# A change to a kernel

A Trainium2 kernel in raw Bass. Each change is traced through the code before it is run; then its result is given, and at the end why.

## The inputs

From the reference program:

~~~python
kernel_name = 'mk_flamingo_gated_d1_seqx_r4_2f8323'
~~~

The reference program's inputs, by name, type and shape:

~~~text
x: float32 [16, 128, 1024]
ctx_4096: float32 [16, 128, 1024]
g_xattn: float32 [1]
g_ffn: float32 [1]
L0_xattn_Wq: float32 [1024, 1024]
L0_xattn_bq: float32 [1024]
L0_xattn_Wk: float32 [1024, 1024]
L0_xattn_bk: float32 [1024]
L0_ffn_A_w: float32 [512, 1024]
L0_ffn_B_w: float32 [1024, 512]
L0_ffn_Wq_w: float32 [16, 1024]
L0_ffn_keys: float32 [64, 16]
~~~

## The kernel

This version passes the check below. Parts that the changes do not touch are left out, as marked.

~~~python
import concourse.bass as bass
from concourse import mybir
from contextlib import ExitStack
class SelfSync:
    def __init__(self, eng, sem):
        self.eng, self.sem, self.n = eng, sem, 0
    def restart(self):
        self.eng.sem_clear(self.sem)
        self.n = 0
    def done(self, ins):
        self.n += 1
        ins.then_inc(self.sem, 1)
        self.eng.wait_ge(self.sem, self.n)
def gated_xattn_moe(nc, x, x_t, ctx, ctx_t, smalls, ident_d, wq_d, wk_d, a_t, b_t, router_w, keys_t, out):
    f32, f32r, i32 = mybir.dt.float32, mybir.dt.float32r, mybir.dt.int32
    ALU, ACT, AX = mybir.AluOpType, mybir.ActivationFunctionType, mybir.AxisListType
    P = 128
    T, D = x.shape
    KD = D // P
    GT = 512
    NG = T // GT
    JB = GT // P
    NT = T // P
    H2 = D // 2
    NB = b_t.shape[0]
    KB = NB // P
    NE = keys_t.shape[1]
    RANK = NB // NE
    RD = keys_t.shape[0]
    ZC = NB // 2 + NE // 2
    SCALE = float(D) ** -0.5
    SCALING = 32 / 16
    EPS = 1e-5
    LOW = -3e38
    MAGIC = float(0x5F3759DF)
    x1_d = nc.dram_tensor("x1_scratch", (T, D), f32, kind="Internal").ap()
    ctx_mgr = ExitStack()
    with ctx_mgr:
        def sem(name):
            return ctx_mgr.enter_context(nc.semaphore(name))
        def persistent(name, shape, dt):
            return ctx_mgr.enter_context(nc.sbuf_tensor(name, shape, dt))
        class Region:
            def __init__(self):
                self.stack = ExitStack()
            def tensor(self, name, shape, dt):
                return self.stack.enter_context(nc.sbuf_tensor(name, shape, dt))
            def again(self):
                self.stack.close()
                self.stack = ExitStack()
        ident = persistent("ident", [P, P], f32)
        ones = persistent("ones", [P, P], f32)
        small = persistent("small", [P, 2 * KD + 2], f32)
        bq_c, bk_c = small[:, 0:KD], small[:, KD:2 * KD]
        tanh_g = persistent("tanh_g", [P, 2], f32)
        neg_mean_w = persistent("neg_mean_w", [P, KD], f32)
        bn = persistent("bn", [P, 12], f32)
        mv = persistent("mv", [P, 2], f32)
        uk = persistent("uk", [P, KD + 1], f32)
        kb_part = persistent("kb_part", [P, 1], f32)
        kb_junk = persistent("kb_junk", [P, KD], f32)
        c_cols = persistent("c_cols", [P, JB], f32)
        rs = persistent("rs", [P, 4, JB], f32)
        rstd = rs[:, 0, 0:1]
        mv2 = persistent("mv2", [P, JB, 2], f32)
        ln2 = persistent("ln2", [P, 2, NT], f32)
        row_max = persistent("row_max", [P, 1], f32)
        neg_max = persistent("neg_max", [P, 2], f32)
        row_sum = persistent("row_sum", [P, 2], f32)
        att_scale = persistent("att_scale", [P, 2], f32)
        top8 = persistent("top8", [P, 16], f32)
        neg_top = persistent("neg_top", [P, 1], f32)
        gate_sum = persistent("gate_sum", [P, 2], f32)
        gate_scale = persistent("gate_scale", [P, 4], f32)
        acc_u = persistent("acc_u", [P, D], f32)
        v_bc = persistent("v_bc", [P, D], f32)
        r_m = Region()
# ... lines 78 to 85 left out
        ct = r_3.tensor("ct", [P, 2, KD, GT], f32r)
        ct_raw = r_3.tensor("ct_raw", [P, KD, GT], f32)
# ... lines 88 to 90 left out
        xnt = r_3.tensor("xnt", [P, 2, KD, P], f32r)
# ... lines 92 to 96 left out
        logits = r_2.tensor("logits", [P, 2, P], f32)
# ... lines 98 to 113 left out
        art = r_m.tensor("art", [P, 2, KD, 2, ZC], f32r)
# ... lines 115 to 117 left out
        ps = ctx_mgr.enter_context(nc.psum_tensor("ps", [P, 8, 512], f32))
# ... lines 119 to 122 left out
        mean_done, wq_hi, wq_lo = sem("mean_done"), sem("wq_hi"), sem("wq_lo")
        wk_hi, wk_lo, wk_used = sem("wk_hi"), sem("wk_lo"), sem("wk_used")
        u_acc, v_acc = sem("u_acc"), sem("v_acc")
        mt_done, mt_hi, mt_lo = sem("mt_done"), sem("mt_hi"), sem("mt_lo")
        uv_ready, uv_done, uk_set, v_set = sem("uv_ready"), sem("uv_done"), sem("uk_set"), sem("v_set")
        ct_in = [sem(f"ct_in{i}") for i in range(2)]
        ct_hi, ct_lo = sem("ct_hi"), [sem(f"ct_lo{i}") for i in range(2)]
        g_done, g_set = sem("g_done"), sem("g_set")
        xt_in = sem("xt_in")
        x_in = [sem(f"x_in{i}") for i in range(JB)]
        c_in = [sem(f"c_in{i}") for i in range(JB)]
        c_done, sc_done, cb_set = sem("c_done"), sem("sc_done"), sem("cb_set")
        max_done, exp_done = sem("max_done"), sem("exp_done")
        at_done, at_hi, at_lo = sem("at_done"), sem("at_hi"), sem("at_lo")
        cn_hi, cn_lo = sem("cn_hi"), sem("cn_lo")
        att_done, x1_done, x1_stats = sem("att_done"), sem("x1_done"), sem("x1_stats")
        x1_st = [sem(f"x1_st{i}") for i in range(JB)]
        a_in = [sem(f"a_in{i}") for i in range(2)]
        b_in = [sem(f"b_in{i}") for i in range(2)]
        r_done, ar_hi, ar_lo, ar_pool, b_hi, b_lo = (
            sem(n) for n in ("r_done", "ar_hi", "ar_lo", "ar_pool", "b_hi", "b_lo"))
        POOL_A = (2, 5, 7)
        DVE_A = tuple(k for k in range(KD) if k not in POOL_A)
        x1_in = [sem(f"x1_in{i}") for i in range(4)]
        ln2_set, xn_set = sem("ln2_set"), sem("xn_set")
# ... lines 148 to 154 left out
        def wait_wk_used(eng, n):
            half, k = divmod(n, KD)
            if k == KD - 1:
                eng.wait_ge(mt_done, 8 * (half + 1))
            else:
                eng.wait_ge(wk_used, n - half + 1)
        def f(ap):
            return ap.bitcast(f32)
        @block.sync
        def _(sp):
            def load_wk(n):
                if n >= 2:
                    sp.wait_ge(wk_lo, n - 1)
                    sp.wait_ge(v_acc, n - 1)
                half, k = divmod(n, KD)
                sp.dma_start(wk_raw[:, n % 2, :], wk_d[k * P:(k + 1) * P, half * H2:(half + 1) * H2])\
                    .then_inc(wk_in[n % 2], 16)
# ... lines 172 to 183 left out
            def load_ct(g, h):
                sp.dma_start(ct_raw[:, h * 4:(h + 1) * 4, :],
                             ctx_t[h * H2:(h + 1) * H2, bass.ds(g * GT, GT)].rearrange("(k p) t -> p k t", p=P))\
                    .then_inc(ct_in[h], 16)
# ... lines 188 to 192 left out
            def load_xt(g):
                sp.dma_start(xt[:], x_t[:, bass.ds(g * GT, GT)].rearrange("(k p) t -> p k t", p=P))\
                    .then_inc(xt_in, 16)
            def load_c(g, j):
                sp.dma_start(c_nat[:, j, :], ctx[bass.ds(g * GT + j * P, P), :]).then_inc(c_in[j], 16)
            def load_x(g, j):
                sp.dma_start(x_nat[:, j, :], x[bass.ds(g * GT + j * P, P), :]).then_inc(x_in[j], 16)
            for j in range(JB):
                load_c(0, j)
            load_xt(0)
            sp.wait_ge(v_acc, 2 * KD)
            sp.dma_start(rw[:], router_w).then_inc(rk_in, 16)
            sp.dma_start(kt[:], keys_t).then_inc(rk_in, 16)
            for h in range(2):
                sp.wait_ge(ct_lo[h], 4)
                load_ct(1, h)
            for j in range(JB):
                load_x(0, j)
            def group(g, more_ct, between=None):
                if more_ct:
                    for h in range(2):
                        sp.wait_ge(ct_lo[h], g * 4 + 8)
                        load_ct(g + 2, h)
                sp.wait_ge(sc_done, g * JB + JB)
                load_xt(g + 1)
                for j in range(JB):
                    sp.wait_ge(cn_lo, g * JB + (j + 1))
                    load_c(g + 1, j)
                    if between and j == JB - 1:
                        between()
                    sp.wait_ge(x1_done, g * JB + (j + 1))
                    sp.dma_start(x1_d[bass.ds(g * GT + j * P, P), :], x_nat[:, j, :]).then_inc(x1_st[j], 16)
                    if j >= 1:
                        sp.wait_ge(x1_st[j - 1], g * 16 + 16)
                        sp.wait_ge(x1_stats, g * JB + j)
                        load_x(g + 1, j - 1)
                sp.wait_ge(x1_st[JB - 1], g * 16 + 16)
                sp.wait_ge(x1_stats, g * JB + JB)
                load_x(g + 1, JB - 1)
            def load_x1(t, slot):
                sp.dma_start(x1[slot][:], x1_d[bass.ds(t * P, P), :]).then_inc(x1_in[slot], 16)
            def load_first_weights():
                sp.wait_ge(g_done, NG * KD)
                for h in range(2):
                    if h == 1:
                        load_x1(0, 0)
                    sp.dma_start(at_raw[:, 4 * h:4 * h + 4, :],
                                 a_t[h * H2:(h + 1) * H2, :].rearrange("(k p) n -> p k n", p=P))\
                        .then_inc(a_in[h], 16)
                load_x1(1, 1)
# ... lines 243 to 251 left out
            def store_out(t, u):
                sp.wait_ge(fin_set, t + 1)
                sp.dma_start(out[bass.ds(t * P, P), :], x1[u][:]).then_inc(out_st[u], 16)
            def next_tile(t, u, n):
                sp.wait_ge(out_st[u], n)
                load_x1(t + 4, u)
            for j in range(JB):
                sp.wait_ge(x1_done, (NG - 1) * JB + j + 1)
                sp.dma_start(x1_d[(NG - 1) * GT + j * P:(NG - 1) * GT + (j + 1) * P, :], x_nat[:, j, :])\
                    .then_inc(x1_st[j], 16)
                store_out(j, j)
                next_tile(j, j, 16)
            for j in range(JB):
                sp.wait_ge(x1_st[j], 16 * NG)
            with sp.Fori(0, 2) as i:
                for w in range(4):
# ... lines 268 to 277 left out
        @block.gpsimd
        def _(pool):
            pool.memset(ones[:], 1.0).then_inc(ones_set, 1)
            def split_ct(g, k):
                pool.wait_ge(ct_hi, g * KD + (k + 1))
                nc.gpsimd.tensor_tensor(ct[:, 1, k, :], ct_raw[:, k, :], f(ct[:, 0, k, :]), ALU.subtract)\
                    .then_inc(ct_lo[1], 1)
            for n in range(2 * KD):
                pool.wait_ge(wk_hi, n + 1)
                nc.gpsimd.tensor_tensor(wk[:, n % 2, 1, :], wk_raw[:, n % 2, :], f(wk[:, n % 2, 0, :]),
                                        ALU.subtract).then_inc(wk_lo, 1)
                if n - (KD + 2) >= 4:
                    split_ct(0, n - (KD + 2))
            for k in (KD - 2, KD - 1):
                split_ct(0, k)
            def split_c(g, j):
                pool.wait_ge(cn_hi, g * JB + (j + 1))
                nc.gpsimd.tensor_tensor(cn[:, 1, :], c_nat[:, j, :], f(cn[:, 0, :]), ALU.subtract)\
                    .then_inc(cn_lo, 1)
            with pool.Fori(0, NG - 1) as g:
                for k in range(KD // 2, KD):
                    split_ct(g + 1, k)
                for j in range(JB):
                    split_c(g, j)
            for k in POOL_A:
                pool.wait_ge(ar_hi, k + 2)
                nc.gpsimd.tensor_tensor(art[:, 1, k, :, 0:NB // 2],
                                        at_raw[:, k, :].rearrange("p (c n) -> p c n", c=2),
                                        f(art[:, 0, k, :, 0:NB // 2]), ALU.subtract).then_inc(ar_pool, 1)
            split_c(NG - 1, 0)
            for k in range(KB):
                pool.wait_ge(b_hi, k + 1)
                nc.gpsimd.tensor_tensor(bt[:, 1, k, :], bt_raw[:, k, :], f(bt[:, 0, k, :]), ALU.subtract)\
                    .then_inc(b_lo, 1)
            for j in range(1, JB):
                split_c(NG - 1, j)
        @block.scalar
        def _(act):
# ... lines 316 to 319 left out
            def split_wk(n):
                act.wait_ge(wk_in[n % 2], 16 * (n // 2 + 1))
                if n >= 2:
                    wait_wk_used(act, n - 2)
                nc.scalar.activation(wk[:, n % 2, 0, :], wk_raw[:, n % 2, :], ACT.Copy).then_inc(wk_hi, 1)
            def evac_mt(p, b):
                act.wait_ge(mt_done, 8 * p + b + 1)
                nc.scalar.activation(mt[:, 0, 4 * p + b % 4, (b // 4) * H2:(b // 4 + 1) * H2], ps[:, b, :],
                                     ACT.Copy).then_inc(mt_hi, 1)
# ... lines 329 to 340 left out
            def split_ct(g, k):
                act.wait_ge(ct_in[k // 4], g * 16 + 16)
                nc.scalar.activation(ct[:, 0, k, :], ct_raw[:, k, :], ACT.Copy).then_inc(ct_hi, 1)
            for n in range(KD + 2, 2 * KD):
                split_wk(n)
# ... lines 346 to 350 left out
            def evac_g(g, i):
                act.wait_ge(g_done, g * KD + (i + 1))
                nc.scalar.activation(gbuf[:, i, :], ps[:, i % 2, :], ACT.Identity, bias=uk[:, i:i + 1])\
                    .then_inc(g_set, 1)
# ... lines 355 to 359 left out
            def exp(g, j):
                act.wait_ge(max_done, g * JB + (j + 1))
                nc.scalar.activation(probs[:, j % 2, :], logits[:, j % 2, :], ACT.Exp,
                                     bias=neg_max[:, j % 2:j % 2 + 1], scale=SCALE,
                                     accum_out=row_sum[:, j % 2:j % 2 + 1]).then_inc(exp_done, 1)
            def split_at(g, j):
                act.wait_ge(at_done, g * JB + (j + 1))
                nc.scalar.activation(at[:, 0, :], ps[:, 7, j * P:(j + 1) * P], ACT.Copy).then_inc(at_hi, 1)
            def split_c(g, j):
                act.wait_ge(c_in[j], g * 16 + 16)
                if j > 0:
                    act.wait_ge(att_done, g * JB + j)
                nc.scalar.activation(cn[:, 0, :], c_nat[:, j, :], ACT.Copy).then_inc(cn_hi, 1)
            def evac_c(g):
                act.wait_ge(sc_done, g * JB + JB)
                nc.scalar.activation(c_bc[:], ps[:, 4, :], ACT.Identity, bias=uk[:, KD:KD + 1]).then_inc(cb_set, 1)
# ... lines 376 to 390 left out
            def split_a(k):
                act.wait_ge(a_in[k // 4], 16)
                nc.scalar.activation(art[:, 0, k, :, 0:NB // 2], at_raw[:, k, :].rearrange("p (c n) -> p c n", c=2),
                                     ACT.Copy).then_inc(ar_hi, 1)
            def split_b(k):
                act.wait_ge(b_in[k // (KB // 2)], 16)
                nc.scalar.activation(bt[:, 0, k, :], bt_raw[:, k, :], ACT.Copy).then_inc(b_hi, 1)
            def normalize(t, u, n):
                act.wait_ge(x1_in[u], n)
                nc.scalar.activation(xn[:], x1[u][:], ACT.Identity, bias=ln2[:, 1, bass.ds(t, 1)],
                                     scale=ln2[:, 0, bass.ds(t, 1)]).then_inc(xn_set, 1)
            def split_xt(s):
                for h in range(2):
                    act.wait_ge(xt_done, s * 2 + (h + 1))
                    nc.scalar.activation(xnt[:, 0, 4 * h:4 * h + 4, :].rearrange("p k t -> p (k t)"),
                                         ps[:, 2 + h, :], ACT.Copy).then_inc(xt_hi, 1)
            def split_zt(s, to=zgt):
                act.wait_ge(zt_done, s + 1)
                nc.scalar.activation(to[:, 0, :, :].rearrange("p k t -> p (k t)"), ps[:, 4, :], ACT.Copy)\
                    .then_inc(zt_hi, 1)
            def exp_top(s):
                act.wait_ge(top_done, s + 1)
                nc.scalar.activation(sc[:, 3, :], sc[:, 0, :], ACT.Exp, bias=neg_top[:]).then_inc(e_done, 1)
# ... lines 414 to 418 left out
            for k in range(KD // 2):
                split_a(k)
            act.wait_ge(ln2_set, NG - 1)
            normalize(0, 0, 16)
            evac_c(last_g)
            for k in range(KD // 2, KD):
                if k == KD // 2 + 1:
                    split_xt(0)
                split_a(k)
            split_c(last_g, 0)
            normalize(1, 1, 16)
            exp(last_g, 0)
            for k in range(KB):
                split_b(k)
            exp_top(0)
            split_xt(1)
            for s in range(1, JB + 1):
                j = s - 1
                split_zt(s - 1)
                split_at(last_g, j)
                if j + 1 < JB:
                    exp(last_g, j + 1)
                normalize(s + 1, (s + 1) % 4, 16 * ((s + 1) // 4 + 1))
                if j + 1 < JB:
                    split_c(last_g, j + 1)
                exp_top(s)
                split_xt(s + 1)
            def tile(s, u, n):
                split_zt(s - 1)
                normalize(s + 1, u, n)
                exp_top(s)
                split_xt(s + 1)
            with act.Fori(0, 2) as i:
                for w in range(4):
                    if w == 2:
                        act.wait_ge(ln2_set, i + 3)
                    tile(i * 4 + (w + 5), (w + 2) % 4, i * 16 + 16 * ((w + 6) // 4 + 1))
            for s in range(NT - 3, NT - 1):
# ... lines 457 to 461 left out
        def _(dve):
            own = SelfSync(dve, dve_self)
            def tt(out_, a, b, op):
                return nc.vector.tensor_tensor(out_, a, b, op)
            def row_stats(src, to=mv[:]):
                nc.vector.bn_stats(bn[:, 0:6], src[:, 0:H2])
                own.done(nc.vector.bn_stats(bn[:, 6:12], src[:, H2:D]))
                return nc.vector.bn_aggr(to, bn[:])
            def rstd_of(var, w):
                y, v, h, a = (rs[:, c, 0:w] for c in range(4))
                nc.vector.tensor_scalar(h, var, -0.5, -0.5 * EPS, ALU.mult, ALU.add)
                own.done(nc.vector.tensor_scalar(v, var, EPS, None, ALU.add))
                own.done(nc.vector.tensor_scalar(a.bitcast(i32), v.bitcast(i32), 1, None, ALU.logical_shift_right))
                own.done(nc.vector.tensor_scalar(y.bitcast(i32), a.bitcast(i32), -1.0, MAGIC, ALU.mult, ALU.add))
                for step in range(3):
                    if w == 1:
                        own.done(nc.vector.scalar_tensor_tensor(a, y, h, y, ALU.mult, ALU.mult))
                    else:
                        own.done(tt(a, y, y, ALU.mult))
                        own.done(tt(a, a, h, ALU.mult))
                    own.done(nc.vector.scalar_tensor_tensor(y, a, 1.5, y, ALU.add, ALU.mult))
            def add_to_v(n):
                half, k = divmod(n, KD)
                dve.wait_ge(wk_in[n % 2], 16 * (n // 2 + 1))
                if n > 0:
                    dve.wait_ge(v_acc, n)
                vh = v_bc[:, half * H2:(half + 1) * H2]
                raw = wk_raw[:, n % 2, :]
                if k == 0:
                    nc.vector.tensor_scalar(vh, raw, bq_c[:, 0:1], None, ALU.mult).then_inc(v_acc, 1)
                else:
                    nc.vector.scalar_tensor_tensor(vh, raw, bq_c[:, k:k + 1], vh, ALU.mult, ALU.add)\
                        .then_inc(v_acc, 1)
            def evac_mt(p, b):
                dve.wait_ge(mt_hi, 8 * p + b + 1)
                cols = slice((b // 4) * H2, (b // 4 + 1) * H2)
                tt(mt[:, 1, 4 * p + b % 4, cols], ps[:, b, :], f(mt[:, 0, 4 * p + b % 4, cols]), ALU.subtract)\
                    .then_inc(mt_lo, 1)
            for k in range(KD):
# ... lines 501 to 510 left out
                for h in range(2):
                    dve.wait_ge(wq_hi, 2 * k + h + 1)
                    cols = slice(h * H2, (h + 1) * H2)
                    nc.vector.scalar_tensor_tensor(wq[:, 1, k, cols], raw[:, cols], neg_mean_w[:, k:k + 1],
                                                   f(wq[:, 0, k, cols]), ALU.add, ALU.subtract).then_inc(wq_lo, 1)
                if k == 0:
                    nc.vector.tensor_scalar(acc_u[:], raw, bk_c[:, 0:1], None, ALU.mult).then_inc(u_acc, 1)
                else:
                    nc.vector.scalar_tensor_tensor(acc_u[:], raw, bk_c[:, k:k + 1], acc_u[:],
                                                   ALU.mult, ALU.add).then_inc(u_acc, 1)
                dve.wait_ge(u_acc, k + 1)
            own.done(nc.vector.tensor_tensor(kb_junk[:], bq_c, bk_c, ALU.mult))
            own.done(nc.vector.tensor_reduce(kb_part[:], kb_junk[:], AX.X, ALU.add))
            own.done(row_stats(acc_u))
            own.done(nc.vector.tensor_scalar(acc_u[:], acc_u[:], mv[:, 0:1], None, ALU.subtract))
            add_to_v(KD)
            for b in range(8):
                evac_mt(0, b)
                if b == 3:
                    add_to_v(KD + 1)
            def split_ct(g, k):
                dve.wait_ge(ct_hi, g * KD + (k + 1))
                tt(ct[:, 1, k, :], ct_raw[:, k, :], f(ct[:, 0, k, :]), ALU.subtract).then_inc(ct_lo[0], 1)
            for n in range(KD + 2, 2 * KD):
                add_to_v(n)
                if n - (KD + 2) < KD // 2:
                    split_ct(0, n - (KD + 2))
            dve.wait_ge(v_acc, 2 * KD)
            nc.vector.tensor_copy(kb_junk[:, 0:1], kb_part[:]).then_inc(uv_ready, 1)
            for b in range(8):
                evac_mt(1, b)
            dve.wait_ge(uv_done, 1)
            own.done(nc.vector.tensor_copy(v_bc[:].rearrange("p (h n) -> p h n", h=2), ps[:, 5:7, :]))
            def c_column(g, j):
                dve.wait_ge(c_in[j], g * 16 + 16)
                if not (isinstance(g, int) and g == 0 and j == 0):
                    dve.wait_ge(c_done, g * JB + j)
                nc.vector.scalar_tensor_tensor(acc_u[:], c_nat[:, j, :], 1.0, v_bc[:], ALU.mult, ALU.mult,
                                               accum_out=c_cols[:, j:j + 1]).then_inc(c_done, 1)
            for j in range(JB):
                c_column(0, j)
            def softmax_head(g, j):
                dve.wait_ge(x_in[j], g * 16 + 16)
                own.done(row_stats(x_nat[:, j, :]))
                rstd_of(mv[:, 1:2], 1)
                if j == 0:
                    dve.wait_ge(cb_set, g + 1)
                if j >= 2:
                    dve.wait_ge(exp_done, g * JB + (j - 1))
                own.done(nc.vector.scalar_tensor_tensor(
                    logits[:, j % 2, :], ps[:, 7, j * P:(j + 1) * P], rstd,
                    c_bc[:, j * P:(j + 1) * P], ALU.mult, ALU.add))
                own.done(nc.vector.tensor_reduce(row_max[:], logits[:, j % 2, :], AX.X, ALU.max))
                nc.vector.tensor_scalar(neg_max[:, j % 2:j % 2 + 1], row_max[:], -SCALE, None, ALU.mult)\
                    .then_inc(max_done, 1)
            def split_at(g, j):
                dve.wait_ge(at_hi, g * JB + (j + 1))
                tt(at[:, 1, :], ps[:, 7, j * P:(j + 1) * P], f(at[:, 0, :]), ALU.subtract).then_inc(at_lo, 1)
                own.done(nc.vector.reciprocal(att_scale[:, 0:1], row_sum[:, j % 2:j % 2 + 1]))
                own.done(tt(att_scale[:, 1:2], att_scale[:, 0:1], tanh_g[:, 0:1], ALU.mult))
            def add_attended(g, j, bank):
                dve.wait_ge(att_done, g * JB + (j + 1))
                xj = x_nat[:, j, :].rearrange("p (h n) -> p h n", h=2)
                nc.vector.scalar_tensor_tensor(xj, ps[:, bank:bank + 2, :], att_scale[:, 1:2], xj,
                                               ALU.mult, ALU.add).then_inc(x1_done, 1)
                dve.wait_ge(x1_done, g * JB + (j + 1))
                row_stats(x_nat[:, j, :], mv2[:, j, :]).then_inc(x1_stats, 1)
                dve.wait_ge(x1_stats, g * JB + (j + 1))
            def group_norms(g):
                rstd_of(mv2[:, :, 1], JB)
                nc.vector.tensor_copy(ln2[:, 0, bass.ds(g * JB, JB)], rs[:, 0, :])
                nc.vector.scalar_tensor_tensor(ln2[:, 1, bass.ds(g * JB, JB)], mv2[:, :, 0], -1.0, rs[:, 0, :],
                                               ALU.mult, ALU.mult).then_inc(ln2_set, 1)
                dve.wait_ge(ln2_set, g + 1)
            dve.wait_ge(tanh_done, 1)
            with dve.Fori(0, NG - 1) as g:
                own.restart()
                for k in range(KD // 2):
                    split_ct(g + 1, k)
                softmax_head(g, 0)
                for j in range(JB):
                    split_at(g, j)
                    if j + 1 < JB:
                        softmax_head(g, j + 1)
                    if j >= 1:
                        c_column(g + 1, j - 1)
                    if j == JB - 1:
                        c_column(g + 1, j)
                    add_attended(g, j, 5)
                group_norms(g)
            own.restart()
            def split_a(k):
                dve.wait_ge(ar_hi, k + 2)
                tt(art[:, 1, k, :, 0:NB // 2], at_raw[:, k, :].rearrange("p (c n) -> p c n", c=2),
                   f(art[:, 0, k, :, 0:NB // 2]), ALU.subtract).then_inc(ar_lo, 1)
            def split_xt(s):
                for h in range(2):
                    dve.wait_ge(xt_hi, s * 2 + (h + 1))
                    tt(xnt[:, 1, 4 * h:4 * h + 4, :].rearrange("p k t -> p (k t)"), ps[:, 2 + h, :],
                       f(xnt[:, 0, 4 * h:4 * h + 4, :]).rearrange("p k t -> p (k t)"), ALU.subtract)\
                        .then_inc(xt_lo, 1)
            def split_zt(s, to=zgt):
                dve.wait_ge(zt_hi, s + 1)
                tt(to[:, 1, :, :].rearrange("p k t -> p (k t)"), ps[:, 4, :],
                   f(to[:, 0, :, :]).rearrange("p k t -> p (k t)"), ALU.subtract).then_inc(zt_lo, 1)
            def gates(s, u):
                dve.wait_ge(z_done, s + 1)
                own.done(nc.vector.tensor_copy(sc[:, 0, :].rearrange("p (c e) -> p c e", c=2),
                                               ps[:, 0:2, NB // 2:ZC]))
                own.done(nc.vector.max(top8[:, 0:8], sc[:, 0, :]))
                nc.vector.tensor_scalar(neg_top[:], top8[:, 0:1], -1.0, None, ALU.mult).then_inc(top_done, 1)
                own.done(nc.vector.match_replace(sc[:, 1, :], top8[:, 0:8], sc[:, 0, :], LOW))
                own.done(nc.vector.max(top8[:, 8:16], sc[:, 1, :]))
                own.done(nc.vector.match_replace(sc[:, 2, :], top8[:, 8:16], sc[:, 1, :], LOW))
                dve.wait_ge(e_done, s + 1)
                own.done(nc.vector.scalar_tensor_tensor(gate[:], sc[:, 2, :], LOW, sc[:, 3, :], ALU.is_equal,
                                                        ALU.mult, accum_out=gate_sum[:, 0:1]))
                nc.vector.tensor_tensor(
                    zg[:].rearrange("p (c e r) -> p c e r", c=2, r=RANK),
                    ps[:, 0:2, 0:NB // 2].rearrange("p c (e r) -> p c e r", r=RANK),
                    gate[:].rearrange("p (c e) -> p c e", c=2).unsqueeze(3).to_broadcast([P, 2, NE // 2, RANK]),
                    ALU.mult).then_inc(zg_set, 1)
                own.done(nc.vector.reciprocal(gate_sum[:, 1:2], gate_sum[:, 0:1]))
                own.done(nc.vector.scalar_tensor_tensor(gate_scale[:, u:u + 1], gate_sum[:, 1:2], SCALING,
                                                        tanh_g[:, 1:2], ALU.mult, ALU.mult))
            def finish(s, u):
                dve.wait_ge(o_done, s + 1)
                xu = x1[u][:].rearrange("p (h n) -> p h n", h=2)
                nc.vector.scalar_tensor_tensor(xu, ps[:, 5:7, :], gate_scale[:, u:u + 1], xu, ALU.mult, ALU.add)\
                    .then_inc(fin_set, 1)
            last_g = NG - 1
            dve.wait_ge(ar_hi, 1)
            tt(art[:, 1, :, :, NB // 2:ZC], ps[:, 1, :].rearrange("p (k c e) -> p k c e", k=KD, c=2),
               f(art[:, 0, :, :, NB // 2:ZC]), ALU.subtract).then_inc(ar_lo, 1)
            for k in DVE_A:
                if k == DVE_A[4]:
                    split_xt(0)
                split_a(k)
            softmax_head(last_g, 0)
            gates(0, 0)
            split_xt(1)
            for s in range(1, JB + 1):
                j = s - 1
                split_zt(s - 1)
                split_at(last_g, j)
                if j + 1 < JB:
                    softmax_head(last_g, j + 1)
                add_attended(last_g, j, 2)
                gates(s, s % 4)
                split_xt(s + 1)
                finish(s - 1, (s - 1) % 4)
            group_norms(last_g)
            def tile(s, u):
                split_zt(s - 1)
                gates(s, u)
                split_xt(s + 1)
                finish(s - 1, (u - 1) % 4)
            with dve.Fori(0, 2) as i:
# ... lines 669 to 678 left out
            for h in range(2):
                dve.wait_ge(last_o, h + 1)
                cols = slice(h * H2, (h + 1) * H2)
                nc.vector.scalar_tensor_tensor(x1[3][:, cols], ps[:, 5 + h, :], gate_scale[:, 3:4], x1[3][:, cols],
                                               ALU.mult, ALU.add).then_inc(last_fin, 1)
        @block.tensor
        def _(pe):
            HILO = ((0, 0), (0, 1), (1, 0))
            pe.wait_ge(ones_set, 1)
            for _ in range(10):
                nc.tensor.matmul(ps[:, 7, 0:P], ones[:], ones[:], start=True, stop=True)
            for p in range(2):
                for k in range(KD):
                    n = p * KD + k
                    pe.wait_ge(wk_lo, n + 1)
                    for b in range(8):
# ... lines 695 to 703 left out
                        if k == KD - 1:
                            last.then_inc(mt_done, 1)
                    if k < KD - 1:
                        last.then_inc(wk_used, 1)
            def g_chunk(g, i):
                if not isinstance(g, int) or g > 0:
                    pe.wait_ge(g_set, g * KD + (i - 1))
                elif i >= 2:
                    pe.wait_ge(g_set, i - 1)
                else:
                    pe.wait_ge(mt_lo, 8 + i + 1)
                for k in range(KD):
                    if i == 0:
                        pe.wait_ge(ct_lo[k // 4], g * 4 + (k % 4 + 1))
                        if isinstance(g, int) and g == 0 and k >= 4:
                            pe.wait_ge(mt_lo, 8 + (k - 4) + 1)
                    for q, (a, c) in enumerate(HILO):
                        last = nc.tensor.matmul(ps[:, i % 2, :], mt[:, a, k, i * P:(i + 1) * P], ct[:, c, k, :],
                                                start=(k == 0 and q == 0), stop=(k == KD - 1 and q == 2))
                last.then_inc(g_done, 1)
            g_chunk(0, 0)
            pe.wait_ge(uv_ready, 1)
# ... lines 726 to 730 left out
            for h in range(2):
                last = nc.tensor.matmul(ps[:, 5 + h, :], ones[:], v_bc[:, h * H2:(h + 1) * H2], start=True, stop=True)
            last.then_inc(uv_done, 1)
            for i in range(1, KD):
                g_chunk(0, i)
            pe.wait_ge(ident_in, 16)
            def scores(g):
                pe.wait_ge(xt_in, g * 16 + 16)
                pe.wait_ge(g_set, g * KD + KD)
                for j in range(JB):
                    cols = slice(j * P, (j + 1) * P)
                    for k in range(KD):
                        nc.tensor.matmul(ps[:, 7, cols], xt[:, k, cols], gbuf[:, k, cols],
                                         start=(k == 0), stop=(k == KD - 1))
                    pe.wait_ge(c_done, g * JB + (j + 1))
                    nc.tensor.matmul(ps[:, 4, cols], c_cols[:, j:j + 1].to_broadcast([P, P]), ident[:],
                                     start=True, stop=True).then_inc(sc_done, 1)
            def transpose_probs(g, j):
                pe.wait_ge(exp_done, g * JB + (j + 1))
                nc.tensor.transpose(ps[:, 7, j * P:(j + 1) * P], probs[:, j % 2, :], ident[:]).then_inc(at_done, 1)
            def attend(g, j, bank):
                pe.wait_ge(at_lo, g * JB + (j + 1))
                pe.wait_ge(cn_lo, g * JB + (j + 1))
                for h in range(2):
                    for q, (a, c) in enumerate(HILO):
                        last = nc.tensor.matmul(ps[:, bank + h, :], at[:, a, :], cn[:, c, h * H2:(h + 1) * H2],
                                                start=(q == 0), stop=(q == 2))
                last.then_inc(att_done, 1)
            with pe.Fori(0, NG - 1) as g:
                scores(g)
# ... lines 761 to 771 left out
            for k in range(KD):
                last = nc.tensor.matmul(ps[:, 1, k * NE:(k + 1) * NE], rw[:, k * P:(k + 1) * P], kt[:],
                                        start=True, stop=True)
            last.then_inc(r_done, 1)
            scores(NG - 1)
            def transpose_x(s):
                pe.wait_ge(xn_set, s + 1)
                for h in range(2):
                    for k in range(4):
                        c = 4 * h + k
                        last = nc.tensor.transpose(ps[:, 2 + h, k * P:(k + 1) * P], xn[:, c * P:(c + 1) * P], ident[:])
                    last.then_inc(xt_done, 1)
            def experts_in(s, ks=range(KD), first=False):
                for k in ks:
                    if k % 4 == 0:
                        pe.wait_ge(xt_lo, s * 2 + (k // 4 + 1))
                    if first:
                        if k in POOL_A:
                            pe.wait_ge(ar_pool, POOL_A.index(k) + 1)
                        else:
                            pe.wait_ge(ar_lo, DVE_A.index(k) + 2)
                    for q, (a, c) in enumerate(HILO):
                        for h in range(2):
                            last = nc.tensor.matmul(ps[:, h, 0:ZC], xnt[:, a, k, :], art[:, c, k, h, :],
                                                    start=(k == 0 and q == 0), stop=(k == KD - 1 and q == 2))
                if ks[-1] == KD - 1:
                    last.then_inc(z_done, 1)
            def transpose_z(s):
                pe.wait_ge(zg_set, s + 1)
                for k in range(KB):
                    last = nc.tensor.transpose(ps[:, 4, k * P:(k + 1) * P], zg[:, k * P:(k + 1) * P], ident[:])
                last.then_inc(zt_done, 1)
            def experts_out(s, ks=range(KB), first=False):
                if ks[0] == 0:
                    pe.wait_ge(zt_lo, s + 1)
                    if first:
                        pe.wait_ge(b_lo, KB)
                    else:
                        pe.wait_ge(fin_set, s)
                for k in ks:
                    for q, (a, c) in enumerate(HILO):
                        for h in range(2):
                            last = nc.tensor.matmul(ps[:, 5 + h, :], zgt[:, a, k, :], bt[:, c, k, h * H2:(h + 1) * H2],
                                                    start=(k == 0 and q == 0), stop=(k == KB - 1 and q == 2))
                if ks[-1] == KB - 1:
                    last.then_inc(o_done, 1)
            last_g = NG - 1
            transpose_x(0)
            experts_in(0, first=True)
            transpose_x(1)
            transpose_probs(last_g, 0)
            transpose_z(0)
            for s in range(1, JB + 1):
                j = s - 1
                experts_in(s, range(KD // 2))
                pe.wait_ge(xt_lo, s * 2 + 2)
                attend(last_g, j, 2)
                experts_in(s, range(KD // 2, KD))
                pe.wait_ge(x1_done, last_g * JB + j + 1)
                transpose_x(s + 1)
                experts_out(s - 1, first=(s == 1))
                if j + 1 < JB:
                    transpose_probs(last_g, j + 1)
                transpose_z(s)
            with pe.Fori(JB + 1, NT - 1) as s:
                experts_in(s)
                transpose_x(s + 1)
                experts_out(s - 1)
# ... lines 840 to 846 left out
            for h in range(2):
                for k in range(KB):
                    for q, (a, c) in enumerate(HILO):
                        last = nc.tensor.matmul(ps[:, 5 + h, :], zgt_last[:, a, k, :],
                                                bt[:, c, k, h * H2:(h + 1) * H2], start=(k == 0 and q == 0), stop=(k == KB - 1 and q == 2))
                last.then_inc(last_o, 1)
def kernel(x, ctx_4096, g_xattn, g_ffn, L0_xattn_Wq, L0_xattn_bq, L0_xattn_Wk, L0_xattn_bk,
           L0_ffn_A_w, L0_ffn_B_w, L0_ffn_Wq_w, L0_ffn_keys):
# ... lines 855 to 857 left out
    B, S, D = x.shape
    x2, c2 = np.reshape(x, (B * S, D)), np.reshape(ctx_4096, (B * S, D))
    def columns(v):
        return np.reshape(v, (-1, 128)).T
# ... lines 862 to 871 left out
    args = [nc.dram_tensor(f"in_{k}", v.shape, mybir.dt.from_np(v.dtype), kind="ExternalInput").ap()
            for k, v in arrays.items()]
    out = nc.dram_tensor("out_x", (B * S, D), mybir.dt.float32, kind="ExternalOutput").ap()
# ... lines 875 to 878 left out
~~~

## The check

Each version is built for the chip and then run in the instruction-level simulator with its race detector on. The run must end, and the outputs must be finite and agree with the reference within bounds. A version can fail by a data race, a semaphore race, a deadlock, NaN or inf, wrong values, a read of memory that it has not written, or a refusal by the build. The simulator fills memory that was never written with NaN and refuses most reads of bytes that still belong to an earlier tile.

## Change 1, to the kernel above

~~~diff
--- before.py
+++ after.py
@@ -61,7 +61,7 @@
         kb_junk = persistent("kb_junk", [P, KD], f32)
         c_cols = persistent("c_cols", [P, JB], f32)
         rs = persistent("rs", [P, 4, JB], f32)
-        rstd = rs[:, 0, 0:1]
+        r1 = persistent("r1", [P, JB], f32)
         mv2 = persistent("mv2", [P, JB, 2], f32)
         ln2 = persistent("ln2", [P, 2, NT], f32)
         row_max = persistent("row_max", [P, 1], f32)
@@ -126,7 +126,8 @@
         mt_done, mt_hi, mt_lo = sem("mt_done"), sem("mt_hi"), sem("mt_lo")
         uv_ready, uv_done, uk_set, v_set = sem("uv_ready"), sem("uv_done"), sem("uk_set"), sem("v_set")
         ct_in = [sem(f"ct_in{i}") for i in range(2)]
-        ct_hi, ct_lo = sem("ct_hi"), [sem(f"ct_lo{i}") for i in range(2)]
+        ct_hi, ct_lo, ct_pool = sem("ct_hi"), sem("ct_lo"), sem("ct_pool")
+        CD, CP = 3, KD - 3
         g_done, g_set = sem("g_done"), sem("g_set")
         xt_in = sem("xt_in")
         x_in = [sem(f"x_in{i}") for i in range(JB)]
@@ -204,14 +205,18 @@
             sp.dma_start(rw[:], router_w).then_inc(rk_in, 16)
             sp.dma_start(kt[:], keys_t).then_inc(rk_in, 16)
             for h in range(2):
-                sp.wait_ge(ct_lo[h], 4)
+                if h == 0:
+                    sp.wait_ge(ct_lo, CD)
+                sp.wait_ge(ct_pool, (KD // 2 - CD, CP)[h])
                 load_ct(1, h)
             for j in range(JB):
                 load_x(0, j)
             def group(g, more_ct, between=None):
                 if more_ct:
                     for h in range(2):
-                        sp.wait_ge(ct_lo[h], g * 4 + 8)
+                        if h == 0:
+                            sp.wait_ge(ct_lo, g * CD + 2 * CD)
+                        sp.wait_ge(ct_pool, g * CP + (CP + (KD // 2 - CD, CP)[h]))
                         load_ct(g + 2, h)
                 sp.wait_ge(sc_done, g * JB + JB)
                 load_xt(g + 1)
@@ -281,12 +286,12 @@
             def split_ct(g, k):
                 pool.wait_ge(ct_hi, g * KD + (k + 1))
                 nc.gpsimd.tensor_tensor(ct[:, 1, k, :], ct_raw[:, k, :], f(ct[:, 0, k, :]), ALU.subtract)\
-                    .then_inc(ct_lo[1], 1)
+                    .then_inc(ct_pool, 1)
             for n in range(2 * KD):
                 pool.wait_ge(wk_hi, n + 1)
                 nc.gpsimd.tensor_tensor(wk[:, n % 2, 1, :], wk_raw[:, n % 2, :], f(wk[:, n % 2, 0, :]),
                                         ALU.subtract).then_inc(wk_lo, 1)
-                if n - (KD + 2) >= 4:
+                if n - (KD + 2) >= CD:
                     split_ct(0, n - (KD + 2))
             for k in (KD - 2, KD - 1):
                 split_ct(0, k)
@@ -295,7 +300,7 @@
                 nc.gpsimd.tensor_tensor(cn[:, 1, :], c_nat[:, j, :], f(cn[:, 0, :]), ALU.subtract)\
                     .then_inc(cn_lo, 1)
             with pool.Fori(0, NG - 1) as g:
-                for k in range(KD // 2, KD):
+                for k in range(CD, KD):
                     split_ct(g + 1, k)
                 for j in range(JB):
                     split_c(g, j)
@@ -430,12 +435,13 @@
             exp(last_g, 0)
             for k in range(KB):
                 split_b(k)
-            exp_top(0)
             split_xt(1)
             for s in range(1, JB + 1):
                 j = s - 1
+                split_at(last_g, j)
+                if s == 1:
+                    exp_top(0)
                 split_zt(s - 1)
-                split_at(last_g, j)
                 if j + 1 < JB:
                     exp(last_g, j + 1)
                 normalize(s + 1, (s + 1) % 4, 16 * ((s + 1) // 4 + 1))
@@ -530,10 +536,10 @@
                     add_to_v(KD + 1)
             def split_ct(g, k):
                 dve.wait_ge(ct_hi, g * KD + (k + 1))
-                tt(ct[:, 1, k, :], ct_raw[:, k, :], f(ct[:, 0, k, :]), ALU.subtract).then_inc(ct_lo[0], 1)
+                tt(ct[:, 1, k, :], ct_raw[:, k, :], f(ct[:, 0, k, :]), ALU.subtract).then_inc(ct_lo, 1)
             for n in range(KD + 2, 2 * KD):
                 add_to_v(n)
-                if n - (KD + 2) < KD // 2:
+                if n - (KD + 2) < CD:
                     split_ct(0, n - (KD + 2))
             dve.wait_ge(v_acc, 2 * KD)
             nc.vector.tensor_copy(kb_junk[:, 0:1], kb_part[:]).then_inc(uv_ready, 1)
@@ -549,16 +555,18 @@
                                                accum_out=c_cols[:, j:j + 1]).then_inc(c_done, 1)
             for j in range(JB):
                 c_column(0, j)
-            def softmax_head(g, j):
+            def norm1(g, j):
                 dve.wait_ge(x_in[j], g * 16 + 16)
                 own.done(row_stats(x_nat[:, j, :]))
                 rstd_of(mv[:, 1:2], 1)
+                own.done(nc.vector.tensor_copy(r1[:, j:j + 1], rs[:, 0, 0:1]))
+            def softmax_head(g, j):
                 if j == 0:
                     dve.wait_ge(cb_set, g + 1)
                 if j >= 2:
                     dve.wait_ge(exp_done, g * JB + (j - 1))
                 own.done(nc.vector.scalar_tensor_tensor(
-                    logits[:, j % 2, :], ps[:, 7, j * P:(j + 1) * P], rstd,
+                    logits[:, j % 2, :], ps[:, 7, j * P:(j + 1) * P], r1[:, j:j + 1],
                     c_bc[:, j * P:(j + 1) * P], ALU.mult, ALU.add))
                 own.done(nc.vector.tensor_reduce(row_max[:], logits[:, j % 2, :], AX.X, ALU.max))
                 nc.vector.tensor_scalar(neg_max[:, j % 2:j % 2 + 1], row_max[:], -SCALE, None, ALU.mult)\
@@ -576,28 +584,38 @@
                 dve.wait_ge(x1_done, g * JB + (j + 1))
                 row_stats(x_nat[:, j, :], mv2[:, j, :]).then_inc(x1_stats, 1)
                 dve.wait_ge(x1_stats, g * JB + (j + 1))
-            def group_norms(g):
-                rstd_of(mv2[:, :, 1], JB)
-                nc.vector.tensor_copy(ln2[:, 0, bass.ds(g * JB, JB)], rs[:, 0, :])
-                nc.vector.scalar_tensor_tensor(ln2[:, 1, bass.ds(g * JB, JB)], mv2[:, :, 0], -1.0, rs[:, 0, :],
-                                               ALU.mult, ALU.mult).then_inc(ln2_set, 1)
-                dve.wait_ge(ln2_set, g + 1)
+            def norm2(g, j, n):
+                rstd_of(mv2[:, j:j + n, 1], n)
+                own.done(nc.vector.tensor_copy(ln2[:, 0, bass.ds(g * JB + j, n)], rs[:, 0, 0:n]))
+                last = nc.vector.scalar_tensor_tensor(ln2[:, 1, bass.ds(g * JB + j, n)], mv2[:, j:j + n, 0], -1.0,
+                                                      rs[:, 0, 0:n], ALU.mult, ALU.mult)
+                if j + n == JB:
+                    last.then_inc(ln2_set, 1)
+                    dve.wait_ge(ln2_set, g + 1)
+                else:
+                    own.done(last)
             dve.wait_ge(tanh_done, 1)
+            for j in range(JB - 1):
+                norm1(0, j)
             with dve.Fori(0, NG - 1) as g:
                 own.restart()
-                for k in range(KD // 2):
+                for k in range(CD):
                     split_ct(g + 1, k)
                 softmax_head(g, 0)
                 for j in range(JB):
                     split_at(g, j)
+                    if j == 0:
+                        norm1(g, JB - 1)
                     if j + 1 < JB:
                         softmax_head(g, j + 1)
                     if j >= 1:
                         c_column(g + 1, j - 1)
+                        norm1(g + 1, j - 1)
                     if j == JB - 1:
                         c_column(g + 1, j)
+                        norm2(g, 0, JB - 1)
                     add_attended(g, j, 5)
-                group_norms(g)
+                norm2(g, JB - 1, 1)
             own.restart()
             def split_a(k):
                 dve.wait_ge(ar_hi, k + 2)
@@ -613,10 +631,10 @@
                 dve.wait_ge(zt_hi, s + 1)
                 tt(to[:, 1, :, :].rearrange("p k t -> p (k t)"), ps[:, 4, :],
                    f(to[:, 0, :, :]).rearrange("p k t -> p (k t)"), ALU.subtract).then_inc(zt_lo, 1)
-            def gates(s, u):
+            def gates(s, u, bank=0):
                 dve.wait_ge(z_done, s + 1)
                 own.done(nc.vector.tensor_copy(sc[:, 0, :].rearrange("p (c e) -> p c e", c=2),
-                                               ps[:, 0:2, NB // 2:ZC]))
+                                               ps[:, bank:bank + 2, NB // 2:ZC]))
                 own.done(nc.vector.max(top8[:, 0:8], sc[:, 0, :]))
                 nc.vector.tensor_scalar(neg_top[:], top8[:, 0:1], -1.0, None, ALU.mult).then_inc(top_done, 1)
                 own.done(nc.vector.match_replace(sc[:, 1, :], top8[:, 0:8], sc[:, 0, :], LOW))
@@ -627,7 +645,7 @@
                                                         ALU.mult, accum_out=gate_sum[:, 0:1]))
                 nc.vector.tensor_tensor(
                     zg[:].rearrange("p (c e r) -> p c e r", c=2, r=RANK),
-                    ps[:, 0:2, 0:NB // 2].rearrange("p c (e r) -> p c e r", r=RANK),
+                    ps[:, bank:bank + 2, 0:NB // 2].rearrange("p c (e r) -> p c e r", r=RANK),
                     gate[:].rearrange("p (c e) -> p c e", c=2).unsqueeze(3).to_broadcast([P, 2, NE // 2, RANK]),
                     ALU.mult).then_inc(zg_set, 1)
                 own.done(nc.vector.reciprocal(gate_sum[:, 1:2], gate_sum[:, 0:1]))
@@ -647,19 +665,20 @@
                     split_xt(0)
                 split_a(k)
             softmax_head(last_g, 0)
-            gates(0, 0)
+            norm1(last_g, JB - 1)
             split_xt(1)
+            gates(0, 0, 5)
             for s in range(1, JB + 1):
                 j = s - 1
+                split_at(last_g, j)
                 split_zt(s - 1)
-                split_at(last_g, j)
                 if j + 1 < JB:
                     softmax_head(last_g, j + 1)
                 add_attended(last_g, j, 2)
                 gates(s, s % 4)
                 split_xt(s + 1)
                 finish(s - 1, (s - 1) % 4)
-            group_norms(last_g)
+            norm2(last_g, 0, JB)
             def tile(s, u):
                 split_zt(s - 1)
                 gates(s, u)
@@ -685,7 +704,7 @@
         def _(pe):
             HILO = ((0, 0), (0, 1), (1, 0))
             pe.wait_ge(ones_set, 1)
-            for _ in range(10):
+            for _ in range(18):
                 nc.tensor.matmul(ps[:, 7, 0:P], ones[:], ones[:], start=True, stop=True)
             for p in range(2):
                 for k in range(KD):
@@ -714,7 +733,10 @@
                     pe.wait_ge(mt_lo, 8 + i + 1)
                 for k in range(KD):
                     if i == 0:
-                        pe.wait_ge(ct_lo[k // 4], g * 4 + (k % 4 + 1))
+                        if k < CD:
+                            pe.wait_ge(ct_lo, g * CD + (k + 1))
+                        else:
+                            pe.wait_ge(ct_pool, g * CP + (k - CD + 1))
                         if isinstance(g, int) and g == 0 and k >= 4:
                             pe.wait_ge(mt_lo, 8 + (k - 4) + 1)
                     for q, (a, c) in enumerate(HILO):
@@ -781,7 +803,7 @@
                         c = 4 * h + k
                         last = nc.tensor.transpose(ps[:, 2 + h, k * P:(k + 1) * P], xn[:, c * P:(c + 1) * P], ident[:])
                     last.then_inc(xt_done, 1)
-            def experts_in(s, ks=range(KD), first=False):
+            def experts_in(s, ks=range(KD), first=False, bank=0):
                 for k in ks:
                     if k % 4 == 0:
                         pe.wait_ge(xt_lo, s * 2 + (k // 4 + 1))
@@ -792,7 +814,7 @@
                             pe.wait_ge(ar_lo, DVE_A.index(k) + 2)
                     for q, (a, c) in enumerate(HILO):
                         for h in range(2):
-                            last = nc.tensor.matmul(ps[:, h, 0:ZC], xnt[:, a, k, :], art[:, c, k, h, :],
+                            last = nc.tensor.matmul(ps[:, bank + h, 0:ZC], xnt[:, a, k, :], art[:, c, k, h, :],
                                                     start=(k == 0 and q == 0), stop=(k == KD - 1 and q == 2))
                 if ks[-1] == KD - 1:
                     last.then_inc(z_done, 1)
@@ -817,13 +839,14 @@
                     last.then_inc(o_done, 1)
             last_g = NG - 1
             transpose_x(0)
-            experts_in(0, first=True)
+            experts_in(0, first=True, bank=5)
             transpose_x(1)
             transpose_probs(last_g, 0)
-            transpose_z(0)
             for s in range(1, JB + 1):
                 j = s - 1
                 experts_in(s, range(KD // 2))
+                if s == 1:
+                    transpose_z(0)
                 pe.wait_ge(xt_lo, s * 2 + 2)
                 attend(last_g, j, 2)
                 experts_in(s, range(KD // 2, KD))
~~~

### Trace

1. Hunks in order.
- `rstd` becomes a persistent `r1` [P, JB], 16 bytes per partition.
- `ct_lo[0..1]` become `ct_lo` (DVE) and `ct_pool` (Pool), with CD=3, CP=5.
- SP: new wait counts before `load_ct`.
- Pool: `split_ct` takes k=3..7, before the loop and in it.
- ACT tail: `split_at` and `exp_top(0)` reordered around `split_zt`.
- DVE: `split_ct` takes k=0..2. `norm1` is cut out of `softmax_head`, and `norm2` replaces `group_norms`.
- DVE loop: `norm1(0,0..2)` is hoisted, with `norm1(g,3)`, `norm1(g+1,j-1)`, `norm2(g,0,3)` and `norm2(g,3,1)` placed inside.
- DVE tail: `gates(0,0,5)` reads banks 5 and 6; `split_at` goes before `split_zt`.
- PE: 18 warm-up matmuls, new ct waits, `experts_in(0)` into banks 5 and 6, `transpose_z(0)` moved into s=1.

2. Names and operands. `r1[:, j:j+1]` is a [P,1] fp32 pointer scalar in SBUF, legal on VectorE. Its writer is the copy in `norm1`, closed by `own.done`. `mv2[:, 3:4, 1]` and `rs[:, 0, 0:1]` are both one column wide, so the shapes agree. The semaphore count is unchanged (two before, two after). The 16 bytes of growth is small.

3. Do the ct counts match? Group 0: DVE does n=10,11,12, giving k=0,1,2 and `ct_lo`=3. Pool does n=13,14,15, giving k=3,4,5, then 6 and 7, so `ct_pool`=5. SP for h=0 waits 3 and 1 (k=3 is the first Pool split), and for h=1 waits 5. Apart from ACT's high copies, those are all the readers of each raw half, and each splitter waited `ct_hi` first. For g=0 in `group`, h=0 waits `ct_lo`>=6 and `ct_pool`>=6, h=1 waits `ct_pool`>=10; these are the counts after group 1. PE: k=3 waits `g*5+1`, k=7 waits `g*5+5`. The mapping is right. ACT's matching splits sit partly in left-out lines; the printed counts are consistent.

4. Are the hoisted norms fed? `norm1(0,j)` for j=0..2 waits `x_in[j]`>=16. SP issues `load_x(0,j)` after `v_acc`>=16, the step 3 counts and `load_ct(1,h)`. None of these needs DVE beyond work it issued earlier. These three pass. `own` is at rest when `own.restart()` clears it, because every `own.done` waits at once.

5. First trip, g=0, j=0. `softmax_head(0,0)` uses `r1[0]`. After `split_at(0,0)`, `norm1(0,3)` waits `x_in[3]`>=16, loaded before the loop. `softmax_head(0,1)` uses `r1[1]`. Then `add_attended(0,0,5)` raises `x1_done` to 1 and `x1_stats` to 1. The trip completes.

6. Trip g=0, j=1. DVE order is `split_at(0,1)`, `softmax_head(0,2)`, `c_column(1,0)`, `norm1(1,0)`, `add_attended(0,1,5)`. Can `norm1(1,0)` be met? It waits `dve.wait_ge(x_in[j], g * 16 + 16)` with g=1, j=0: `x_in[0]`>=32. The first load gave 16, so `load_x(1,0)` must complete.

7. SP in `group(0)` issues that load as `load_x(g + 1, j - 1)` on its j=1 trip. Before it on the same queue stands `sp.wait_ge(x1_done, g * JB + (j + 1))`, which is `x1_done`>=2. The only increment of `x1_done` is in `add_attended`; the second comes from `add_attended(0,1,5)`, which DVE places after `norm1(1,0)`. DVE therefore waits for SP's load, while SP waits for DVE's second residual add. That is a cycle.

8. Could something break it? The diff leaves the x1 part of `group` unchanged. The wait for `x1_done`=2 and the later `load_x` lie in one SP stream, and a blocked wait holds what follows. `c_column(1,0)` just before is satisfiable: `load_c(1,0)` follows only `cn_lo`>=1. In the old code the norm of group g+1 row 0 came at the next trip's `softmax_head(g+1,0)`, after all four adds, so the cycle is new. Lines hiding the call of `group` and its `between` are left out, but `between` runs only at j=3, and a second load of `x_nat[0]` is not printed anywhere. In `group` such a load stands behind `x1_st[0]` and `x1_stats` guards.

9. Later trips have the same shape: `norm1(g+1,1)` at j=2 needs `load_x(g+1,1)` behind `x1_done`>=g*4+3, whose increment follows it on DVE. Every group would stick, whatever the schedule.

10. Tail banks. `experts_in(0)` writes banks 5 and 6 after `xt_lo`>=1, which DVE raises after its last loop `add_attended`; that closes the old readers. `gates(0,0,5)` reads after `z_done`>=1. The next writer, `experts_out(0)`, waits `zt_lo`>=1, which follows `zg_set`. `experts_in(1)` now uses free banks 0 and 1, since bank 1's router result was read before `ar_lo`>=2. No collision.

11. Tail order. ACT `split_at(last,0)` needs `transpose_probs`, which PE issues before s=1. `exp_top(0)` then answers DVE's `e_done` wait. PE's `experts_in(1, 0..3)` needs `xt_lo`>=3, and DVE now runs `split_xt(1)` before `gates(0)`. `transpose_z(0)` follows and then `split_zt(0)`. `attend(0)` needs `at_lo`, raised before `split_zt`. No cycle here. `zg` is rewritten only after `split_zt(0)` has waited `zt_hi`.

12. Scratch reuse. `bn` and `mv` are reused by `norm1` only after the previous `bn_aggr` was waited on through `own` or `x1_stats`. `norm2(g,0,3)` reads `mv2[0..2]`, complete by `x1_stats`. No race appears before the stop.

13. Weighing. The ct split, the bank 5 move and the tail order close. The wait in step 6 cannot be met on any schedule, and it falls in the first loop trip, before any output exists. The forecast is a hang: DVE at `x_in[0]`>=32 and SP at `x1_done`>=2, with PE, ACT and Pool stalling behind them.

Verdict before the run: it deadlocks (chance of passing: 3 in 100).

### Result

The version deadlocked.

~~~text
DeadlockException: Deadlock detected!
simulate(): machine quiescent with 20 timeline(s) still parked — deadlock:
  core 0 I-1507: parked on SemWait { wait: SyncWait { sync_type: semaphore, id: 134, ant_name: Some("x_in0"), wait_mode: sem_ge_reg, wait_value: None, wait_reg: Some("DVE_tmp_1499") }, receive_overhead_ns: 7 }
  core 0 I-3207: parked on SemWait { wait: SyncWait { sync_type: semaphore, id: 153, ant_name: Some("x1_done"), wait_mode: sem_ge_reg, wait_value: None, wait_reg: Some("PE_tmp_2962") }, receive_overhead_ns: 12 }
  core 0 I-4063: parked on SemWait { wait: SyncWait { sync_type: semaphore, id: 153, ant_name: Some("x1_done"), wait_mode: sem_ge_reg, wait_value: None, wait_reg: Some("SP_tmp_202") }, receive_overhead_ns: 0 }
[cut]
~~~

## Trying a fix

Steps 6 and 7 found it: the `x_in0` line is DVE inside `norm1(g + 1, 0)`, and the `SP_tmp_202` line is SP at `x1_done`. Both thresholds are registers and the message is cut. Each moved norm must follow that iteration's `add_attended`, as step 9 implies.

~~~diff
--- before.py
+++ after.py
@@ -611,9 +611,10 @@
                     if j >= 1:
                         c_column(g + 1, j - 1)
-                        norm1(g + 1, j - 1)
                     if j == JB - 1:
                         c_column(g + 1, j)
                         norm2(g, 0, JB - 1)
                     add_attended(g, j, 5)
+                    if j >= 1:
+                        norm1(g + 1, j - 1)
                 norm2(g, JB - 1, 1)
             own.restart()
~~~

Now `add_attended(g, j, 5)` raises `x1_done` to `g*JB+j+1` before DVE waits for row `j-1`, and the earlier row's `x1_stats` is already counted, so SP can load it. At j=3 `between` may precede the load; its printed wait on `g_done` needs no later DVE work. `r1[j-1]` was read by `softmax_head(g, j-1)` already, and `bn` and `mv` stay serial. The main risk is a tail fault that the hang hid, or a left-out wait. Chance of passing: 85 in 100.

The patched version passed the check.

The pass confirms that the `x_in` and `x1_done` cycle is gone and that no further fault shows in the simulator; the patched version was not run on a chip. The cause's "must follow" is too strong: `load_x` in `group` could be issued ahead of the `x1_done` wait. In the patch DVE waits for that load between `add_attended(g, j, 5)` and its next work. The forecast's `between` claim rests partly on left-out PE lines and on the left-out SP lines that call `group`.

## Why change 1 failed

The deciding rule comes from the code: each stream holds what follows a blocked wait, so a load cannot answer a wait that stands ahead of the increment the load itself is held for.

Before the change, row 0's next norm ran in the following trip's `softmax_head`, after all four residual adds, which protected the same SP order.

A chip would hang too (not run). The Trainium skill's page on debugging hangs names unsatisfiable semaphore waits as a cause.

The trace in hindsight. Steps 6 and 7 decided it, and both hold.

Step 8 has a false clause. It says "`load_c(1,0)` follows only `cn_lo`>=1". In `group(0)` the SP stream first passes `sc_done`>=4 and, where `more_ct` is set, `ct_lo`>=6, `ct_pool`>=6 and `ct_pool`>=10. All precede the cycle and can be met, so the finding stands. Step 3 is loose in one place: `ct_pool`>=6 is the count after group 1's first Pool split (k=3), and the count after the whole of group 1 is 10. The threshold is still right for the half with k=0..3.

Step 8 also rests on the unprinted call of `group` and its `between`. The result settles that no hidden load rescues DVE. The tail of steps 10 and 11 was not reached by the failing run, and the scratch reuse of step 12 was reached only in part, up to the first trip's j=1. The patched version keeps the tail lines and moves only the loop's `norm1(g + 1, j - 1)`, so its pass supports the tail order, and the scratch reuse with that norm in its new place, in the simulator.

To carry over. When a consumer's wait on a prefetched buffer is moved earlier in its engine's stream, list every wait that precedes that load on the issuing queue. Check that none needs, directly or through another engine, an increment the consumer's engine issues only after the moved wait.
